# A change to a kernel

A Trainium2 kernel in raw Bass. Each change is traced through the code before it is run; then its result is given, and at the end why.

## The inputs

From the reference program:

~~~python
kernel_name = 'mk_seq_postln_d1_jaxref_r8_557d6e'
~~~

The reference program's inputs, by name, type and shape:

~~~text
L0_attn_x: float32 [8, 512, 128]
L0_attn_Wq: float32 [128, 128]
L0_attn_Wk: float32 [128, 64]
L0_attn_Wv: float32 [128, 64]
L0_attn_Wo: float32 [128, 128]
L0_attn_lambda_q1: float32 [4]
L0_attn_lambda_k1: float32 [4]
L0_attn_lambda_q2: float32 [4]
L0_attn_lambda_k2: float32 [4]
L0_attn_rms_w: float32 [8]
L0_ffn_router_w: float32 [128, 8]
L0_ffn_router_b: float32 [8]
L0_ffn_w1: float32 [8, 128, 1024]
L0_ffn_w2: float32 [8, 512, 128]
~~~

## The kernel

This version passes the check below. Parts that the changes do not touch are left out, as marked.

~~~python
import math
from contextlib import ExitStack
import numpy as np
import concourse.bass as bass
from concourse import mybir
F32 = mybir.dt.float32
BF16 = mybir.dt.bfloat16
U32 = mybir.dt.uint32
ALU = mybir.AluOpType
ACT = mybir.ActivationFunctionType
AX = mybir.AxisListType
B, T, E = 8, 512, 128
P = 128
H, KVH = 16, 8
HD = E // H // 2
NI = T // P
NX = 8
FFN = 512
NF = FFN // P
LAMBDA_INIT = 0.8 - 0.6 * math.exp(-0.3 * 12)
RMS_EPS, LN_EPS = 1e-6, 1e-5
MASKED = -1e30
Q_PART = [0, 0, 0, 1, 1, 2]
K_PART = [0, 1, 2, 0, 1, 0]
TERMS = len(Q_PART)
ROWS = TERMS * HD
MROWS = 3
VW = 2 * HD + 1
SUPER = KVH // 2
NS = B * SUPER
UNITS = ([("A", 0, c) for c in range(4)] + [("B", 0, c) for c in range(4)] + [("C", 0, c) for c in range(4)]
         + [("A", 1, c) for c in range(4)] + [("B", 1, c) for c in range(4)])
NU = len(UNITS)
GROUPS = [("A", 0, 0, 3), ("B", 0, 4, 7), ("C", 0, 8, 11), ("A", 1, 12, 15), ("C", 1, 8, 11), ("B", 1, 16, 19)]
NG = len(GROUPS)
LAST_GROUP = [0] * 4 + [1] * 4 + [4] * 4 + [3] * 4 + [5] * 4
PV_AT = {7: 0, 11: 1, 15: 2, 19: 3}
PV_TAIL_AT = {1: 4, 3: 5}
SLOT = 256
NSLOT = B * T // SLOT + NX - 1
NTILE = B * T // P
MISC = []
for _p in range(SUPER):
    MISC += [(_p, 1, "sel0"), (_p, 4, "turn_max"), (_p, 9, "sel1")]
MISC += [(0, 12, "q"), (0, 15, "q_swap"), (1, 12, "k"), (1, 15, "k_swap"), (3, 12, "v"),
         (2, 18, "turn_attn"), (3, 6, "wo"), (3, 15, "turn_x1"), (3, 18, "router")]
MISC.sort(key=lambda m: m[:2])
PREP = ["q", "q_swap", "k", "k_swap", "v"]
POST = ["turn_attn", "wo", "turn_x1", "router"]
def back(u):
    return u - 3 if u >= 3 else (-2, -1, -3)[u]
def on(b, p, lag):
    return not isinstance(b, int) or 0 <= SUPER * b + p - lag < NS
def used(b, p, name):
    if not isinstance(b, int):
        return True
    if name in PREP:
        return b + 1 < B
    if name in POST:
        return b >= 1
    return on(b, p, 1 if name == "turn_max" else 3)
def uses_before(b, p, name):
    n = len(PREP)
    whole = b if isinstance(b, int) else 1
    for i in range(whole):
        n += sum(used(i, m[0], m[2]) for m in MISC)
    if not isinstance(b, int):
        n = n + (b - 1) * len(MISC)
    for m in MISC:
        if (m[0], m[2]) == (p, name):
            return n
        n = n + (1 if used(b, m[0], m[2]) else 0)
    raise KeyError(name)
TOTAL_MISC = len(PREP) + sum(used(i, m[0], m[2]) for i in range(B + 1) for m in MISC)
def misc_at(b, p, u):
    return [m[2] for m in MISC if m[:2] == (p, u) and used(b, p, m[2])]
def build(nc, xT, x, wq, wqs, wk, wks, wv, wo, lam, rms, router_w, router_b, w12, c_rope, c_ident, c_mask,
          c_sel, c_tri, c_iota, c_one, out):
    with ExitStack() as ctx:
        def sb(name, shape, dt=F32):
            return ctx.enter_context(nc.sbuf_tensor(name, shape, dt))
        def bank(name, width=512):
            return ctx.enter_context(nc.psum_tensor(name, [P, width], F32))
        def sem(name):
            return ctx.enter_context(nc.semaphore(name))
        qk_parts = nc.dram_tensor("qk_parts", (B, 2, TERMS, 4, HD, KVH, T), BF16).ap()
        max_rows = nc.dram_tensor("max_rows", (NS, 3, 4, 2 * NI, P), BF16).ap()
        x_sorted = nc.dram_tensor("x_sorted", (NSLOT * SLOT, E), F32).ap()
        y_sorted = nc.dram_tensor("y_sorted", (NSLOT * SLOT, E), F32).ap()
# ... lines 90 to 106 left out
        rw_s = sb("rw_s", [P, NX])
        rb_s = sb("rb_s", [P, NX])
        half = sb("half", [P, NI])
        eps = sb("eps", [P, 1])
        xt_s = sb("xt_s", [P, T])
        rot1 = sb("rot1", [P, T])
        rot2 = sb("rot2", [P, T])
        rot = sb("rot", [P, T])
        rest = sb("rest", [P, T])
        parts = sb("parts", [P, 2, 3, T], BF16)
# ... lines 117 to 130 left out
        dif = sb("dif", [P, KVH, NI, 2, 2 * HD])
        sq = sb("sq", [P, KVH * NI * 2, 2 * HD])
        ss = sb("ss", [P, KVH * NI * 2])
        rln = sb("rln", [P, KVH * NI * 2])
        rg = sb("rg", [P, KVH * NI * 2])
        nv = sb("nv", [P, KVH * NI * 2])
        ny = sb("ny", [P, KVH * NI * 2])
        rinv = sb("rinv", [P, KVH * NI * 2])
# ... lines 139 to 141 left out
        res = sb("res", [P, NI, E])
        bst = sb("bst", [P, NI, 6])
        bag = sb("bag", [P, NI, 2])
        vare = sb("vare", [P, NI])
        rstd = sb("rstd", [P, NI])
        x1 = sb("x1", [P, NI, E])
        x1t = sb("x1t", [P, T])
        x1_all = sb("x1_all", [P, NTILE, E])
        logit = sb("logit", [P, NTILE, NX])
# ... lines 151 to 179 left out
        s_half = sem("s_half")
        s_vzero = sem("s_vzero")
        s_lam = sem("s_lam")
        s_lexp = sem("s_lexp")
        s_won = sem("s_won")
        s_split = sem("s_split")
        s_written = [sem("s_written_q"), sem("s_written_k")]
        s_vnew = sem("s_vnew")
        s_vaug = sem("s_vaug")
        s_qk = [sem(f"s_qk{i}") for i in range(SUPER)]
# ... lines 190 to 201 left out
        s_rl = sem("s_rl")
        s_post = sem("s_post")
        s_ss = sem("s_ss")
        s_guess = sem("s_guess")
        s_newton = sem("s_newton")
        s_bn = sem("s_bn")
        s_x1 = sem("s_x1")
        s_x1st = sem("s_x1st")
# ... lines 210 to 235 left out
        def iterations(eng, body):
            body(0)
            with eng.Fori(1, B - 1) as b:
                body(b)
            body(B - 1)
            body(B)
        def wait(eng, s, n):
            if not isinstance(n, int) or n > 0:
                eng.wait_ge(s, n)
# ... lines 245 to 250 left out
        ALL_CONST = 16 * len(consts)
        ones_of = [(ka[32 * c + ROWS:32 * c + ROWS + MROWS, c, :, :].rearrange("p k t -> p (k t)"), c_one[0:MROWS])
                   for c in range(4)]
        @block.sync
        def _(sp):
            def write_parts(bn, a):
                wait(sp, s_split, 10 * bn + 5 * a + 5)
                for term, part in enumerate((Q_PART, K_PART)[a]):
                    sp.dma_start(qk_parts[bn, a, term].rearrange("c d k t -> (c d k) t"),
                                 parts[:, a, part, :]).then_inc(s_written[a], 16)
            def load_slot(bn, q):
                if q == 0:
                    for a in range(2):
                        wait(sp, s_written[a], 16 * TERMS * (bn + 1))
                for c in range(4):
                    sp.dma_start(qa[32 * c + ROWS:32 * c + ROWS + MROWS, 2 * q:2 * q + 2, :]
                                 .rearrange("p k t -> p (k t)"), c_one[MROWS:, 0:2 * T]).then_inc(s_qk[q], 16)
                    for a, dst in enumerate((qa, ka[:, c])):
                        sp.dma_start(dst[32 * c:32 * c + ROWS, 2 * q:2 * q + 2, :].rearrange("p k t -> p (k t)"),
                                     qk_parts[bn, a, :, c, :, 2 * q:2 * q + 2, :].rearrange("r d k t -> r d (k t)"))\
                            .then_inc(s_qk[q], 16)
# ... lines 272 to 291 left out
            def body(b):
                for p in range(SUPER):
                    nxt = 4 * b + p + 1
                    if isinstance(b, int):
                        load = SUPER <= nxt < NS
                    else:
                        load = True
                    if load:
                        wait(sp, s_st, NU * (nxt - SUPER + 1))
                        load_slot(b + (p + 1) // SUPER, (p + 1) % SUPER)
                    if on(b, p, 1):
                        s = 4 * b + p - 1
                        q = (p + 3) % SUPER
                        wait(sp, s_free, uses_before(b, p, "turn_max") + 1)
                        sp.dma_start(max_rows[s].rearrange("k c i t -> (k c i) t"), mturn[:, :]).then_inc(s_mw, 16)
                        wait(sp, s_mw, 16 * (s + 1))
                        for c in range(4):
                            sp.dma_start(qa[32 * c + ROWS:32 * c + ROWS + MROWS, 2 * q:2 * q + 2, :]
                                         .rearrange("p k t -> p (k t)"),
                                         max_rows[s, :, c].rearrange("k i t -> k (i t)")).then_inc(s_mrow[q], 16)
                    if used(b, 0, "q") and p in (1, 2):
                        write_parts(b + 1, p - 1)
                    if p == 3 and (not isinstance(b, int) or b + 2 < B):
                        wait(sp, s_free, uses_before(b, 3, "v") + 1)
                        sp.dma_start(xt_s[:, :], xT[:, bass.ds((b + 2) * T, T)]).then_inc(s_xt, 16)
                    if p == 3 and used(b, 3, "wo"):
                        bb = b - 1
                        wait(sp, s_free, uses_before(b, 3, "wo") + 1)
                        if not isinstance(b, int) or b < B:
                            sp.dma_start(xn[:, :, :], x[bass.ds(b * T, T), :].rearrange("(i p) d -> p i d", p=P))\
                                .then_inc(s_xn, 16)
                        wait(sp, s_post, 10 * bb + 10)
                        sp.dma_start(x1_all[:, bass.ds(bb * NI, NI), :], x1[:, :, :]).then_inc(s_x1st, 16)
            body(0)
            with sp.Fori(1, B - 2) as b:
# ... lines 327 to 350 left out
        def _(pe):
            def misc_wait(b, p, name):
                n = name if isinstance(name, int) else uses_before(b, p, name)
                wait(pe, s_free, n)
# ... lines 355 to 372 left out
                def q(kv, i):
                    return qa[:, kv, i * P:(i + 1) * P]
# ... lines 375 to 401 left out
                def k(kv, j):
                    return ka[:, c, kv, j * P:(j + 1) * P]
# ... lines 404 to 432 left out
            def uses(b, p, u):
                for name in misc_at(b, p, u):
# ... lines 435 to 447 left out
                        m = pe.transpose(misc[0:96, 0:P // 2].bitcast(BF16),
                                         msplit[:, :, :, :].rearrange("p k c i -> p (k c i)"), ident_b[:, :])
                    elif name == "turn_attn":
                        wait(pe, s_post, 10 * (b - 1) + 4)
                        for i in range(NI):
                            m = pe.transpose(misc[:, i * P:(i + 1) * P],
                                             dn[:, i, :, :, :].rearrange("p k r v -> p (k r v)"), ident[:, :])
                    elif name == "wo":
                        for i in range(NI):
                            m = pe.matmul(misc[:, i * P:(i + 1) * P], dt_s[:, i * P:(i + 1) * P], wo_n[:, :],
                                          start=True, stop=True)
                    elif name == "turn_x1":
                        wait(pe, s_post, 10 * (b - 1) + 10)
                        for i in range(NI):
                            m = pe.transpose(misc[:, i * P:(i + 1) * P], x1[:, i, :], ident[:, :])
                    elif name == "router":
# ... lines 464 to 472 left out
            def body(b):
                for p in range(SUPER):
                    for u in range(NU):
                        if on(b, p, 0):
                            nat(b, p, u)
                        if on(b, p, 2):
                            st(b, p, u)
                            if u in PV_AT:
                                pv((4 * b + p - 2, (p + 2) % SUPER), PV_AT[u], p == 2, b)
                        if on(b, p, 3) and u in PV_TAIL_AT:
                            pv((4 * b + p - 3, (p + 1) % SUPER), PV_TAIL_AT[u], False, None)
                        uses(b, p, u)
# ... lines 485 to 489 left out
            def turn_x(k, j, par):
                wait(pe, s_xs[par], 16 * (k + 1))
                wait(pe, s_xst, j)
                for a in range(SLOT // P):
                    m = pe.transpose(banks[4][:, a * P:(a + 1) * P], xs[:, par, a, :], ident[:, :])
                m.then_inc(s_xturn, 1)
            def hidden(k, j, par):
                wait(pe, s_xst, j + 1)
                wait(pe, s_wg[par], 16 * (k + 1))
                for f in range(NF):
                    wait(pe, s_u, NF * (j - 1) + f + 1)
                    for h in range(2):
                        m = pe.matmul(banks[f][:, h * SLOT:(h + 1) * SLOT],
                                      wbuf[:, par, h * FFN + f * P:h * FFN + (f + 1) * P], xst[:, par, :],
                                      start=h == 0, stop=True, skip_group_check=h == 1)
                    m.then_inc(s_h, 1)
            def down(j, par):
                wait(pe, s_u, NF * (j + 1))
                wait(pe, s_ycopy, j - 1)
                for a in range(SLOT // P):
                    for f in range(NF):
                        m = pe.matmul(banks[5 + par][:, a * P:(a + 1) * P], u_s[:, par, f, a * P:(a + 1) * P],
                                      wbuf[:, par, 2 * FFN + f * P:2 * FFN + (f + 1) * P],
                                      start=f == 0, stop=f == NF - 1)
                m.then_inc(s_y, 1)
# ... lines 515 to 518 left out
            def pair(k):
                hidden(k, 2 * k + 1, 1)
                down(2 * k, 0)
                turn_x(k + 1, 2 * k + 2, 0)
                hidden(k + 1, 2 * k + 2, 0)
                down(2 * k + 1, 1)
# ... lines 525 to 532 left out
        def _(act):
            act.wait_ge(s_lam, 2)
            nc.scalar.activation(lam_d[:, 2:4], lam_d[:, 0:2], ACT.Exp).then_inc(s_lexp, 1)
            def exp(b, p, u):
                s = 4 * b + p - 2
                wait(act, s_st, NU * s + u + 1)
                wait(act, s_pv, NG * (s - 1) + LAST_GROUP[u] + 1)
                nc.scalar.activation(prob[:, u, :], st_b[u % 3][:, :], ACT.Exp).then_inc(s_exp, 1)
            def take_v(n):
                act.wait_ge(s_misc, n + 1)
                nc.scalar.activation(v_new[:, :, :, :].rearrange("p i k v -> p (i k v)"), misc[:, 0:256],
                                     ACT.Copy).then_inc(s_free, 1)
            def take(b, p, u):
                for name in misc_at(b, p, u):
                    if name not in ("sel0", "sel1", "turn_max", "turn_attn", "turn_x1", "v"):
                        continue
                    n = uses_before(b, p, name)
                    if name == "v":
                        wait(act, s_vaug, b + 1)
                        take_v(n)
                        continue
                    if name == "turn_max":
                        wait(act, s_mw, 16 * (4 * b + p - 1))
                    if name in ("sel0", "sel1"):
                        s = 4 * b + p - 3
                        q = (p + 1) % SUPER
                        if q == 0 and name == "sel0":
                            wait(act, s_post, 10 * (b - 1) + 1)
                        wait(act, s_misc, n + 1)
                        nc.scalar.activation(on_s[:, 2 * q + int(name[3]), :, :, :]
                                             .rearrange("p i c v -> p (i c v)"), misc[:, 0:NI * 4 * VW],
                                             ACT.Copy).then_inc(s_free, 1)
                        continue
                    wait(act, s_misc, n + 1)
                    if name == "turn_max":
                        dst, src = mturn[:, :], misc[0:96, 0:P // 2].bitcast(BF16)
                    elif name == "turn_attn":
                        dst, src = dt_s[:, :], misc[:, :]
                    else:
                        dst, src = x1t[:, :], misc[:, :]
                    nc.scalar.activation(dst, src, ACT.Copy).then_inc(s_free, 1)
            def take_ot(s, kk):
                wait(act, s_pv, NG * s + (3 if kk == 0 else 6))
                nc.scalar.activation(ot[:, kk, :], pv_b[:, :], ACT.Copy).then_inc(s_ot, 1)
            take_v(4)
            def body(b):
                for p in range(SUPER):
                    for u in range(NU):
                        if on(b, p, 2):
                            exp(b, p, u)
                            if u == 17:
                                take_ot(4 * b + p - 2, 0)
                        if on(b, p, 3) and u == 5:
                            take_ot(4 * b + p - 3, 1)
                        if u:
                            take(b, p, u - 1)
                        if used(b, p, "wo") and (p, u) == (2, 14):
                            bb = b - 1
                            wait(act, s_ss, bb + 1)
                            wait(act, s_half, 2)
                            nc.scalar.activation(rln[:, :], ss[:, :], ACT.Ln, bias=eps[:, 0:1]).then_inc(s_guess, 1)
                            wait(act, s_guess, 2 * bb + 1)
                            nc.scalar.activation(rg[:, :], rln[:, :], ACT.Exp, scale=-0.5).then_inc(s_guess, 1)
            iterations(act, body)
            act.wait_ge(s_route, 2)
            nc.scalar.activation(rt["e"][:, :, :].rearrange("p n e -> p (n e)"),
                                 rt["d"][:, :, :].rearrange("p n e -> p (n e)"), ACT.Exp).then_inc(s_rexp, 1)
            def slot(j):
                for f in range(NF):
                    wait(act, s_h, NF * j + f + 1)
                    wait(act, s_u, NF * (j - 1) + f + 1)
                    nc.scalar.activation(sa[:, f, :], banks[f][:, 0:SLOT], ACT.Silu).then_inc(s_silu, 1)
            def take_y(j, par):
                wait(act, s_y, j + 1)
                nc.scalar.activation(ys[:, par, :, :].rearrange("p a d -> p (a d)"), banks[5 + par][:, 0:SLOT],
                                     ACT.Copy).then_inc(s_ycopy, 1)
# ... lines 609 to 620 left out
        def _(pool):
            def pwait(s, n):
                wait(pool, s, n)
                if not isinstance(n, int):
                    pool.nop(nofuse=True)
            pool.memset(ka[:, 2:4].rearrange("p c k t -> p (c k t)").bitcast(F32), 0.0).then_inc(s_clear, 1)
            pool.memset(half[:, :], -0.5).then_inc(s_half, 1)
            pool.memset(eps[:, :], 2 * HD * RMS_EPS).then_inc(s_half, 1)
            pool.memset(v_aug[:, :, :, :].rearrange("p i k v -> p (i k v)"), 0.0).then_inc(s_vzero, 1)
            pool.wait_ge(s_vzero, 1)
            pool.memset(v_aug[:, :, :, 2 * HD:VW].rearrange("p i k v -> p (i k) v"), 1.0).then_inc(s_vzero, 1)
            def split(bn, a, n_free):
                n = 10 * bn + 5 * a
                pwait(s_free, n_free)
                pwait(s_split, n)
                nc.gpsimd.tensor_tensor(rot[:, :], rot1[:, :], rot2[:, :], ALU.add).then_inc(s_split, 1)
                pwait(s_written[a], 16 * TERMS * bn)
                pwait(s_split, n + 1)
                nc.gpsimd.tensor_copy(parts[:, a, 0, :], rot[:, :]).then_inc(s_split, 1)
                pwait(s_split, n + 2)
                nc.gpsimd.tensor_tensor(rest[:, :], rot[:, :], parts[:, a, 0, :], ALU.subtract).then_inc(s_split, 1)
                pwait(s_split, n + 3)
                nc.gpsimd.tensor_copy(parts[:, a, 1, :], rest[:, :]).then_inc(s_split, 1)
                pwait(s_split, n + 4)
                nc.gpsimd.tensor_tensor(parts[:, a, 2, :], rest[:, :], parts[:, a, 1, :], ALU.subtract)\
                    .then_inc(s_split, 1)
            def mask(b, p, u):
                kind = UNITS[u][0]
                s = 4 * b + p - 2
                pwait(s_exp, NU * s + u + 1)
                if kind == "A":
                    v, pattern = prob[:, u, 0:P], [[1, P]]
                elif kind == "B":
                    v = prob[:, u, :].rearrange("p (n t) -> p n t", t=P)[:, 0:4:3, :]
                    pattern = [[0, 2], [1, P]]
                else:
                    v = prob[:, u, :].rearrange("p (n t) -> p n t", t=P)[:, 0:4:2, :]
                    pattern = [[0, 2], [1, P]]
                nc.gpsimd.affine_select(out=v, in_=v, compare_op=ALU.is_ge, fill=0.0, base=0, pattern=pattern,
                                        channel_multiplier=-1).then_inc(s_masked, 1)
            def negate(b, p):
                s = 4 * b + p - 1
                par = (p + 1) % 2
                n = 6 * s
                src = mr[:, par]
                pwait(s_max, (NU + 1) * (s + 1))
                pwait(s_neg, n)
                nc.gpsimd.tensor_scalar(mneg[:, :, 0:2], src[:, :, 0:5:4], -1.0, None, ALU.mult).then_inc(s_neg, 1)
                nc.gpsimd.tensor_scalar(mneg[:, :, 2:4], src[:, :, 5:7], -1.0, None, ALU.mult).then_inc(s_neg, 1)
                pwait(s_mw, 16 * s)
                pwait(s_neg, n + 2)
                nc.gpsimd.tensor_copy(msplit[:, 0], mneg[:, :, :]).then_inc(s_neg, 1)
                pwait(s_neg, n + 3)
                nc.gpsimd.tensor_tensor(mrest[:, :, :], mneg[:, :, :], msplit[:, 0], ALU.subtract).then_inc(s_neg, 1)
                pwait(s_neg, n + 4)
                nc.gpsimd.tensor_copy(msplit[:, 1], mrest[:, :, :]).then_inc(s_neg, 1)
                pwait(s_neg, n + 5)
                nc.gpsimd.tensor_tensor(msplit[:, 2], mrest[:, :, :], msplit[:, 1], ALU.subtract)\
                    .then_inc(s_neg, 1)
            NG4 = KVH * NI * 2
            def subtract(bb):
                n = 10 * bb
                pwait(s_rl, 2 * bb + 2)
                pwait(s_post, n)
                nc.gpsimd.tensor_tensor(at[:, :, :],
                                        on_s[:, :, :, :, :].rearrange("p k i c v -> p (k i c) v")[:, :, 0:2 * HD],
                                        rl[:, :, :, :].rearrange("p k i c -> p (k i c)").unsqueeze(2)
                                        .to_broadcast([P, 2 * NG4, 2 * HD]), ALU.mult).then_inc(s_post, 1)
                pwait(s_post, n + 1)
                pair = at[:, :, :].rearrange("p (n j) v -> p n j v", j=2)
                nc.gpsimd.tensor_tensor(dif[:, :, :, :, :].rearrange("p k i r v -> p (k i r) v"),
                                        pair[:, :, 0, :], pair[:, :, 1, :], ALU.add)\
                    .then_inc(s_post, 1)
                pwait(s_post, n + 2)
                flat = dif[:, :, :, :, :].rearrange("p k i r v -> p (k i r) v")
                nc.gpsimd.tensor_tensor(sq[:, :, :], flat, flat, ALU.mult).then_inc(s_post, 1)
            def rms_norm(bb):
                n = 10 * bb + 3
                pwait(s_newton, 4 * (bb + 1))
                pwait(s_post, n)
                nc.gpsimd.tensor_tensor(dn[:, :, :, :, :].rearrange("p i k r v -> p k i r v"), dif[:, :, :, :, :],
                                        rinv[:, :].rearrange("p (k i r) -> p k i r", k=KVH, i=NI).unsqueeze(4)
                                        .to_broadcast([P, KVH, NI, 2, 2 * HD]), ALU.mult)\
                    .then_inc(s_post, 1)
            def layer_norm(bb):
                n = 10 * bb + 4
                pwait(s_bn, 8 * bb + 8)
                pwait(s_post, n)
                nc.gpsimd.tensor_scalar(vare[:, :], bag[:, :, 1], LN_EPS, None, ALU.add).then_inc(s_post, 1)
                pwait(s_post, n + 1)
                nc.gpsimd.tensor_tensor(rstd[:, :], vare[:, :], half[:, 0:NI], ALU.pow).then_inc(s_post, 1)
                pwait(s_x1st, 16 * bb)
                for i in range(NI):
                    pwait(s_post, n + 2)
                    nc.gpsimd.tensor_scalar(x1[:, i, :], res[:, i, :], bag[:, i, 0:1], rstd[:, i:i + 1],
                                            ALU.subtract, ALU.mult).then_inc(s_post, 1)
            pool.wait_ge(s_half, 2)
            for a in range(2):
                split(0, a, 2 * a + 2)
            def body(b):
                for p in range(SUPER):
                    for u in range(NU):
                        if on(b, p, 2):
                            mask(b, p, u)
                        if u == 2 and on(b, p, 1):
                            negate(b, p)
                        if u == 17 and p < 2 and used(b, p, "q"):
                            split(b + 1, p, uses_before(b, p, ("q_swap", "k_swap")[p]) + 1)
                        if p == 2 and u == 5 and (not isinstance(b, int) or b < B):
                            pwait(s_free, v_free(b))
                            if isinstance(b, int):
                                wait(pool, s_pv, NG * 4 * b)
                            else:
                                pwait(s_pv, NG * 4 * b)
                            if isinstance(b, int) and b == 0:
                                pool.wait_ge(s_vzero, 2)
                            nc.gpsimd.tensor_copy(v_aug[:, :, :, 0:2 * HD].rearrange("p i k v -> p (i k) v"),
                                                  v_new[:, :, :, :].rearrange("p i k v -> p (i k) v"))\
                                .then_inc(s_vaug, 1)
                        if used(b, p, "wo"):
                            if (p, u) == (2, 12):
                                subtract(b - 1)
                            if (p, u) == (2, 16):
                                rms_norm(b - 1)
                            if (p, u) == (3, 9):
                                layer_norm(b - 1)
            def v_free(b):
                if isinstance(b, int) and b == 0:
                    return len(PREP)
                return uses_before(b - 1, 3, "v") + 1
# ... lines 751 to 776 left out
        def _(dve):
            V = nc.vector
# ... lines 779 to 790 left out
            dve.wait_ge(s_lam, 4)
            V.tensor_scalar(wo_n[:, :], wo_s[:, :], rms_c[:, 0:1], None, ALU.mult).then_inc(s_won, 1)
            def rotate(name, n, bn):
                k = PREP.index(name)
                wait(dve, s_split, 10 * bn + 5 * (k // 2) - 4)
                wait(dve, s_misc, n + 1)
                V.tensor_tensor((rot1, rot2)[k % 2][:, :], misc[:, :], rope[:, k, :], ALU.mult)\
                    .then_inc(s_free, 1)
            def row_max(b, p, u):
                kind, kk, c = UNITS[u]
                s = 4 * b + p
                bk = nat_b[u % 3]
                dst = mr[:, p % 2]
                if u == 0:
                    wait(dve, s_neg, 6 * (s - 2) + 2)
                wait(dve, s_nat, NU * s + u + 1)
                if kind == "A":
                    o, i = dst[:, 2 * c + kk, 6:7], bk[:, :]
                elif kind == "B":
                    o, i = dst[:, 2 * c + kk, 0:4], bk[:, :].rearrange("p (n t) -> p n t", t=P)
                else:
                    o, i = dst[:, 2 * c:2 * c + 2, 4], bk[:, :].rearrange("p (n t) -> p n t", n=2)
                V.tensor_reduce(o, i, AX.X, ALU.max).then_inc(s_max, 1)
                if u == NU - 1:
                    wait(dve, s_max, (NU + 1) * s + NU)
                    V.tensor_reduce(dst[:, :, 5:6], dst[:, :, 1:4], AX.X, ALU.max).then_inc(s_max, 1)
            def take(b, p, u):
                for name in misc_at(b, p, u):
                    if name not in ("q", "q_swap", "k", "k_swap", "wo", "router"):
                        continue
                    n = uses_before(b, p, name)
                    if name == "wo":
                        bb = b - 1
                        wait(dve, s_xn, 16 * (bb + 1))
                        wait(dve, s_post, 10 * bb)
                        wait(dve, s_misc, n + 1)
                        V.tensor_tensor(res[:, :, :], misc[:, :].rearrange("p (i d) -> p i d", i=NI), xn[:, :, :],
                                        ALU.add).then_inc(s_free, 1)
                        wait(dve, s_free, n + 1)
                        for i in range(NI):
                            V.bn_stats(bst[:, i, :], res[:, i, :]).then_inc(s_bn, 1)
                        wait(dve, s_bn, 8 * bb + 4)
                        dve.nop(nofuse=True)
                        for i in range(NI):
                            V.bn_aggr(bag[:, i, :], bst[:, i, :]).then_inc(s_bn, 1)
                    elif name == "router":
                        wait(dve, s_misc, n + 1)
                        V.tensor_tensor(logit[:, bass.ds((b - 1) * NI, NI), :],
                                        misc[:, 0:NI * NX].rearrange("p (i e) -> p i e", i=NI),
                                        rb_s[:, :].unsqueeze(1).to_broadcast([P, NI, NX]), ALU.add)\
                            .then_inc(s_free, 1)
                    else:
                        rotate(name, n, b + 1)
            for n, name in enumerate(PREP[:4]):
                rotate(name, n, 0)
            def body(b):
                for p in range(SUPER):
                    for u in range(NU):
                        if on(b, p, 0):
                            row_max(b, p, u)
                        if u:
                            take(b, p, u - 1)
                        if used(b, p, "wo"):
                            bb = b - 1
                            if (p, u) == (2, 11):
                                wait(dve, s_free, uses_before(b, 2, "sel1") + 1)
                                V.reciprocal(rl[:, :, :, :], on_s[:, :, :, :, 2 * HD]).then_inc(s_rl, 1)
                                wait(dve, s_rl, 2 * bb + 1)
                                second = rl[:, :, :, :].rearrange("p k i (r j) -> p (k i r) j", j=2)[:, :, 1]
                                V.tensor_scalar(second, second, lam_n[:, 0:1], None, ALU.mult).then_inc(s_rl, 1)
                            if (p, u) == (2, 13):
                                wait(dve, s_post, 10 * bb + 3)
                                V.tensor_reduce(ss[:, :], sq[:, :, :], AX.X, ALU.add).then_inc(s_ss, 1)
                            if (p, u) == (2, 15):
                                n = 4 * bb
                                wait(dve, s_ss, bb + 1)
                                wait(dve, s_newton, n)
                                V.tensor_scalar(nv[:, :], ss[:, :], 2 * HD * RMS_EPS, -0.5, ALU.add, ALU.mult)\
                                    .then_inc(s_newton, 1)
                                wait(dve, s_guess, 2 * bb + 2)
                                V.tensor_tensor(ny[:, :], rg[:, :], rg[:, :], ALU.mult).then_inc(s_newton, 1)
                                wait(dve, s_newton, n + 2)
                                V.tensor_tensor(ny[:, :], ny[:, :], nv[:, :], ALU.mult).then_inc(s_newton, 1)
                                wait(dve, s_newton, n + 3)
                                V.scalar_tensor_tensor(rinv[:, :], ny[:, :], 1.5, rg[:, :], ALU.add, ALU.mult)\
                                    .then_inc(s_newton, 1)
            iterations(dve, body)
            E_, D_ = rt, [P, NTILE, NX]
            count = [0]
            def step(ins):
                count[0] += 1
                ins.then_inc(s_route, 1)
                dve.wait_ge(s_route, count[0])
            io_k, io_j = iota[:, 0:16], iota[:, 16:16 + NSLOT]
            io_e, io_p = iota[:, 16 + NSLOT:16 + NSLOT + NX], iota[:, 16 + NSLOT + NX:17 + NSLOT + NX]
            def over(a, shape, axis):
                return a.unsqueeze(axis).to_broadcast(shape)
# ... lines 888 to 930 left out
            def take_x(j, par):
                wait(dve, s_xturn, j + 1)
                wait(dve, s_h, NF * (j - 1))
                V.tensor_copy(xst[:, par, :], banks[4][:, 0:SLOT]).then_inc(s_xst, 1)
            def gate(j, par):
                for f in range(NF):
                    wait(dve, s_silu, NF * j + f + 1)
                    if f == 0:
                        wait(dve, s_y, j - 1)
                    V.tensor_tensor(u_s[:, par, f, :], sa[:, f, :], banks[f][:, SLOT:2 * SLOT], ALU.mult)\
                        .then_inc(s_u, 1)
# ... lines 942 to 970 left out
            def scale(g):
                dve.wait_ge(s_rs2, g + 1)
                for n in range(4 * g, 4 * g + 4):
                    V.tensor_scalar(yg[:, n, :], yg[:, n, :], bag2[:, n, 0:1], rstd2[:, n:n + 1], ALU.subtract,
                                    ALU.mult).then_inc(s_fin, 1)
# ... lines 976 to 980 left out
def kernel(L0_attn_x, L0_attn_Wq, L0_attn_Wk, L0_attn_Wv, L0_attn_Wo, L0_attn_lambda_q1, L0_attn_lambda_k1,
# ... lines 982 to 990 left out
    q_swap = (((2 * kv + r) * 2 + j) * HD + (d ^ 2)).ravel()
    k_col = ((kv * 2 + j) * HD + d).ravel()
    k_swap = ((kv * 2 + j) * HD + (d ^ 2)).ravel()
# ... lines 994 to 999 left out
    scale = HD ** -0.5
# ... lines 1001 to 1005 left out
    before = (np.arange(P)[:, None] < np.arange(P)[None, :]).astype(f)
# ... lines 1007 to 1009 left out
    arrays = {
# ... lines 1011 to 1014 left out
        "rms": np.tile(np.asarray(L0_attn_rms_w), H)[:, None],
# ... lines 1016 to 1025 left out
    args = [nc.dram_tensor(k, v.shape, mybir.dt.from_np(v.dtype), kind="ExternalInput").ap()
            for k, v in arrays.items()]
    args.append(nc.dram_tensor("out_dram", (B * T, E), F32, kind="ExternalOutput").ap())
# ... lines 1029 to 1032 left out
~~~

## The check

Each version is built for the chip and then run in the instruction-level simulator with its race detector on. The run must end, and the outputs must be finite and agree with the reference within bounds. A version can fail by a data race, a semaphore race, a deadlock, NaN or inf, wrong values, a read of memory that it has not written, or a refusal by the build. The simulator fills memory that was never written with NaN and refuses most reads of bytes that still belong to an earlier tile.

## Change 1, to the kernel above

~~~diff
--- before.py
+++ after.py
@@ -6,6 +6,7 @@
 F32 = mybir.dt.float32
 BF16 = mybir.dt.bfloat16
 U32 = mybir.dt.uint32
+I32 = mybir.dt.int32
 ALU = mybir.AluOpType
 ACT = mybir.ActivationFunctionType
 AX = mybir.AxisListType
@@ -36,14 +37,15 @@
 LAST_GROUP = [0] * 4 + [1] * 4 + [4] * 4 + [3] * 4 + [5] * 4
 PV_AT = {7: 0, 11: 1, 15: 2, 19: 3}
 PV_TAIL_AT = {1: 4, 3: 5}
+NEWTON = 12
 SLOT = 256
 NSLOT = B * T // SLOT + NX - 1
 NTILE = B * T // P
 MISC = []
 for _p in range(SUPER):
-    MISC += [(_p, 1, "sel0"), (_p, 4, "turn_max"), (_p, 9, "sel1")]
-MISC += [(0, 12, "q"), (0, 15, "q_swap"), (1, 12, "k"), (1, 15, "k_swap"), (3, 12, "v"),
-         (2, 18, "turn_attn"), (3, 6, "wo"), (3, 15, "turn_x1"), (3, 18, "router")]
+    MISC += [(_p, 1, "sel0"), (_p, 4, "turn_max"), (_p, 10, "sel1")]
+MISC += [(0, 13, "q"), (0, 16, "q_swap"), (1, 13, "k"), (1, 16, "k_swap"), (3, 13, "v"),
+         (3, 6, "turn_attn"), (3, 8, "wo"), (3, 16, "turn_x1"), (3, 19, "router")]
 MISC.sort(key=lambda m: m[:2])
 PREP = ["q", "q_swap", "k", "k_swap", "v"]
 POST = ["turn_attn", "wo", "turn_x1", "router"]
@@ -107,7 +109,6 @@
         rw_s = sb("rw_s", [P, NX])
         rb_s = sb("rb_s", [P, NX])
         half = sb("half", [P, NI])
-        eps = sb("eps", [P, 1])
         xt_s = sb("xt_s", [P, T])
         rot1 = sb("rot1", [P, T])
         rot2 = sb("rot2", [P, T])
@@ -131,8 +132,7 @@
         dif = sb("dif", [P, KVH, NI, 2, 2 * HD])
         sq = sb("sq", [P, KVH * NI * 2, 2 * HD])
         ss = sb("ss", [P, KVH * NI * 2])
-        rln = sb("rln", [P, KVH * NI * 2])
-        rg = sb("rg", [P, KVH * NI * 2])
+        nint = sb("nint", [P, KVH * NI * 2], I32)
         nv = sb("nv", [P, KVH * NI * 2])
         ny = sb("ny", [P, KVH * NI * 2])
         rinv = sb("rinv", [P, KVH * NI * 2])
@@ -144,6 +144,7 @@
         bag = sb("bag", [P, NI, 2])
         vare = sb("vare", [P, NI])
         rstd = sb("rstd", [P, NI])
+        shift = sb("shift", [P, NI])
         x1 = sb("x1", [P, NI, E])
         x1t = sb("x1t", [P, T])
         x1_all = sb("x1_all", [P, NTILE, E])
@@ -183,6 +184,7 @@
         s_lexp = sem("s_lexp")
         s_won = sem("s_won")
         s_split = sem("s_split")
+        s_part = sem("s_part")
         s_written = [sem("s_written_q"), sem("s_written_k")]
         s_vnew = sem("s_vnew")
         s_vaug = sem("s_vaug")
@@ -202,7 +204,6 @@
         s_rl = sem("s_rl")
         s_post = sem("s_post")
         s_ss = sem("s_ss")
-        s_guess = sem("s_guess")
         s_newton = sem("s_newton")
         s_bn = sem("s_bn")
         s_x1 = sem("s_x1")
@@ -254,7 +255,7 @@
         @block.sync
         def _(sp):
             def write_parts(bn, a):
-                wait(sp, s_split, 10 * bn + 5 * a + 5)
+                wait(sp, s_split, 6 * bn + 3 * a + 3)
                 for term, part in enumerate((Q_PART, K_PART)[a]):
                     sp.dma_start(qk_parts[bn, a, term].rearrange("c d k t -> (c d k) t"),
                                  parts[:, a, part, :]).then_inc(s_written[a], 16)
@@ -320,7 +321,7 @@
                         if not isinstance(b, int) or b < B:
                             sp.dma_start(xn[:, :, :], x[bass.ds(b * T, T), :].rearrange("(i p) d -> p i d", p=P))\
                                 .then_inc(s_xn, 16)
-                        wait(sp, s_post, 10 * bb + 10)
+                        wait(sp, s_x1, 4 * bb + 4)
                         sp.dma_start(x1_all[:, bass.ds(bb * NI, NI), :], x1[:, :, :]).then_inc(s_x1st, 16)
             body(0)
             with sp.Fori(1, B - 2) as b:
@@ -448,7 +449,7 @@
                         m = pe.transpose(misc[0:96, 0:P // 2].bitcast(BF16),
                                          msplit[:, :, :, :].rearrange("p k c i -> p (k c i)"), ident_b[:, :])
                     elif name == "turn_attn":
-                        wait(pe, s_post, 10 * (b - 1) + 4)
+                        wait(pe, s_post, 7 * (b - 1) + 4)
                         for i in range(NI):
                             m = pe.transpose(misc[:, i * P:(i + 1) * P],
                                              dn[:, i, :, :, :].rearrange("p k r v -> p (k r v)"), ident[:, :])
@@ -457,7 +458,7 @@
                             m = pe.matmul(misc[:, i * P:(i + 1) * P], dt_s[:, i * P:(i + 1) * P], wo_n[:, :],
                                           start=True, stop=True)
                     elif name == "turn_x1":
-                        wait(pe, s_post, 10 * (b - 1) + 10)
+                        wait(pe, s_x1, 4 * (b - 1) + 4)
                         for i in range(NI):
                             m = pe.transpose(misc[:, i * P:(i + 1) * P], x1[:, i, :], ident[:, :])
                     elif name == "router":
@@ -557,7 +558,7 @@
                         s = 4 * b + p - 3
                         q = (p + 1) % SUPER
                         if q == 0 and name == "sel0":
-                            wait(act, s_post, 10 * (b - 1) + 1)
+                            wait(act, s_post, 7 * (b - 1) + 1)
                         wait(act, s_misc, n + 1)
                         nc.scalar.activation(on_s[:, 2 * q + int(name[3]), :, :, :]
                                              .rearrange("p i c v -> p (i c v)"), misc[:, 0:NI * 4 * VW],
@@ -574,6 +575,13 @@
             def take_ot(s, kk):
                 wait(act, s_pv, NG * s + (3 if kk == 0 else 6))
                 nc.scalar.activation(ot[:, kk, :], pv_b[:, :], ACT.Copy).then_inc(s_ot, 1)
+            def part(bn, a, k):
+                wait(act, s_split, 6 * bn + 3 * a + k + 1)
+                wait(act, s_written[a], 16 * TERMS * bn)
+                nc.scalar.activation(parts[:, a, k, :], (rot, rest)[k][:, :], ACT.Copy).then_inc(s_part, 1)
+            for a in range(2):
+                part(0, a, 0)
+                part(0, a, 1)
             take_v(4)
             def body(b):
                 for p in range(SUPER):
@@ -586,13 +594,15 @@
                             take_ot(4 * b + p - 3, 1)
                         if u:
                             take(b, p, u - 1)
-                        if used(b, p, "wo") and (p, u) == (2, 14):
+                        if used(b, p, "q") and p in (1, 2) and u in (1, 5):
+                            part(b + 1, p - 1, u // 5)
+                        if used(b, p, "wo") and (p, u) == (3, 13):
                             bb = b - 1
-                            wait(act, s_ss, bb + 1)
-                            wait(act, s_half, 2)
-                            nc.scalar.activation(rln[:, :], ss[:, :], ACT.Ln, bias=eps[:, 0:1]).then_inc(s_guess, 1)
-                            wait(act, s_guess, 2 * bb + 1)
-                            nc.scalar.activation(rg[:, :], rln[:, :], ACT.Exp, scale=-0.5).then_inc(s_guess, 1)
+                            wait(act, s_post, 7 * bb + 7)
+                            wait(act, s_x1st, 16 * bb)
+                            for i in range(NI):
+                                nc.scalar.activation(x1[:, i, :], res[:, i, :], ACT.Identity, bias=shift[:, i:i + 1],
+                                                     scale=rstd[:, i:i + 1]).then_inc(s_x1, 1)
             iterations(act, body)
             act.wait_ge(s_route, 2)
             nc.scalar.activation(rt["e"][:, :, :].rearrange("p n e -> p (n e)"),
@@ -625,25 +635,23 @@
                     pool.nop(nofuse=True)
             pool.memset(ka[:, 2:4].rearrange("p c k t -> p (c k t)").bitcast(F32), 0.0).then_inc(s_clear, 1)
             pool.memset(half[:, :], -0.5).then_inc(s_half, 1)
-            pool.memset(eps[:, :], 2 * HD * RMS_EPS).then_inc(s_half, 1)
             pool.memset(v_aug[:, :, :, :].rearrange("p i k v -> p (i k v)"), 0.0).then_inc(s_vzero, 1)
             pool.wait_ge(s_vzero, 1)
             pool.memset(v_aug[:, :, :, 2 * HD:VW].rearrange("p i k v -> p (i k) v"), 1.0).then_inc(s_vzero, 1)
-            def split(bn, a, n_free):
-                n = 10 * bn + 5 * a
+            def add(bn, a, n_free):
                 pwait(s_free, n_free)
-                pwait(s_split, n)
+                pwait(s_split, 6 * bn + 3 * a)
                 nc.gpsimd.tensor_tensor(rot[:, :], rot1[:, :], rot2[:, :], ALU.add).then_inc(s_split, 1)
-                pwait(s_written[a], 16 * TERMS * bn)
-                pwait(s_split, n + 1)
-                nc.gpsimd.tensor_copy(parts[:, a, 0, :], rot[:, :]).then_inc(s_split, 1)
-                pwait(s_split, n + 2)
-                nc.gpsimd.tensor_tensor(rest[:, :], rot[:, :], parts[:, a, 0, :], ALU.subtract).then_inc(s_split, 1)
-                pwait(s_split, n + 3)
-                nc.gpsimd.tensor_copy(parts[:, a, 1, :], rest[:, :]).then_inc(s_split, 1)
-                pwait(s_split, n + 4)
-                nc.gpsimd.tensor_tensor(parts[:, a, 2, :], rest[:, :], parts[:, a, 1, :], ALU.subtract)\
-                    .then_inc(s_split, 1)
+            def rest_of(bn, a, k):
+                pwait(s_part, 4 * bn + 2 * a + k + 1)
+                pwait(s_split, 6 * bn + 3 * a + k + 1)
+                if k == 0:
+                    nc.gpsimd.tensor_tensor(rest[:, :], rot[:, :], parts[:, a, 0, :], ALU.subtract)\
+                        .then_inc(s_split, 1)
+                else:
+                    pwait(s_written[a], 16 * TERMS * bn)
+                    nc.gpsimd.tensor_tensor(parts[:, a, 2, :], rest[:, :], parts[:, a, 1, :], ALU.subtract)\
+                        .then_inc(s_split, 1)
             def mask(b, p, u):
                 kind = UNITS[u][0]
                 s = 4 * b + p - 2
@@ -678,54 +686,58 @@
                 nc.gpsimd.tensor_tensor(msplit[:, 2], mrest[:, :, :], msplit[:, 1], ALU.subtract)\
                     .then_inc(s_neg, 1)
             NG4 = KVH * NI * 2
-            def subtract(bb):
-                n = 10 * bb
+            def over_total(bb):
                 pwait(s_rl, 2 * bb + 2)
-                pwait(s_post, n)
+                pwait(s_post, 7 * bb)
                 nc.gpsimd.tensor_tensor(at[:, :, :],
                                         on_s[:, :, :, :, :].rearrange("p k i c v -> p (k i c) v")[:, :, 0:2 * HD],
                                         rl[:, :, :, :].rearrange("p k i c -> p (k i c)").unsqueeze(2)
                                         .to_broadcast([P, 2 * NG4, 2 * HD]), ALU.mult).then_inc(s_post, 1)
-                pwait(s_post, n + 1)
+            def difference(bb):
+                pwait(s_post, 7 * bb + 1)
                 pair = at[:, :, :].rearrange("p (n j) v -> p n j v", j=2)
                 nc.gpsimd.tensor_tensor(dif[:, :, :, :, :].rearrange("p k i r v -> p (k i r) v"),
-                                        pair[:, :, 0, :], pair[:, :, 1, :], ALU.add)\
-                    .then_inc(s_post, 1)
-                pwait(s_post, n + 2)
+                                        pair[:, :, 0, :], pair[:, :, 1, :], ALU.add).then_inc(s_post, 1)
+            def square(bb):
+                pwait(s_post, 7 * bb + 2)
                 flat = dif[:, :, :, :, :].rearrange("p k i r v -> p (k i r) v")
                 nc.gpsimd.tensor_tensor(sq[:, :, :], flat, flat, ALU.mult).then_inc(s_post, 1)
             def rms_norm(bb):
-                n = 10 * bb + 3
-                pwait(s_newton, 4 * (bb + 1))
-                pwait(s_post, n)
+                pwait(s_newton, NEWTON * (bb + 1))
+                pwait(s_post, 7 * bb + 3)
                 nc.gpsimd.tensor_tensor(dn[:, :, :, :, :].rearrange("p i k r v -> p k i r v"), dif[:, :, :, :, :],
                                         rinv[:, :].rearrange("p (k i r) -> p k i r", k=KVH, i=NI).unsqueeze(4)
-                                        .to_broadcast([P, KVH, NI, 2, 2 * HD]), ALU.mult)\
-                    .then_inc(s_post, 1)
+                                        .to_broadcast([P, KVH, NI, 2, 2 * HD]), ALU.mult).then_inc(s_post, 1)
             def layer_norm(bb):
-                n = 10 * bb + 4
+                n = 7 * bb + 4
                 pwait(s_bn, 8 * bb + 8)
                 pwait(s_post, n)
+                pwait(s_x1, 4 * bb)
                 nc.gpsimd.tensor_scalar(vare[:, :], bag[:, :, 1], LN_EPS, None, ALU.add).then_inc(s_post, 1)
                 pwait(s_post, n + 1)
                 nc.gpsimd.tensor_tensor(rstd[:, :], vare[:, :], half[:, 0:NI], ALU.pow).then_inc(s_post, 1)
-                pwait(s_x1st, 16 * bb)
+                pwait(s_post, n + 2)
                 for i in range(NI):
-                    pwait(s_post, n + 2)
-                    nc.gpsimd.tensor_scalar(x1[:, i, :], res[:, i, :], bag[:, i, 0:1], rstd[:, i:i + 1],
-                                            ALU.subtract, ALU.mult).then_inc(s_post, 1)
-            pool.wait_ge(s_half, 2)
+                    m = nc.gpsimd.tensor_scalar(shift[:, i:i + 1], bag[:, i, 0:1], rstd[:, i:i + 1], -1.0, ALU.mult,
+                                                ALU.mult)
+                m.then_inc(s_post, 1)
+            pool.wait_ge(s_half, 1)
             for a in range(2):
-                split(0, a, 2 * a + 2)
+                add(0, a, 2 * a + 2)
+                rest_of(0, a, 0)
+                rest_of(0, a, 1)
             def body(b):
                 for p in range(SUPER):
                     for u in range(NU):
                         if on(b, p, 2):
                             mask(b, p, u)
-                        if u == 2 and on(b, p, 1):
+                        if u == 0 and on(b, p, 1):
                             negate(b, p)
-                        if u == 17 and p < 2 and used(b, p, "q"):
-                            split(b + 1, p, uses_before(b, p, ("q_swap", "k_swap")[p]) + 1)
+                        if used(b, p, "q"):
+                            if u == 18 and p < 2:
+                                add(b + 1, p, uses_before(b, p, ("q_swap", "k_swap")[p]) + 1)
+                            if u in (3, 7) and p in (1, 2):
+                                rest_of(b + 1, p - 1, u // 7)
                         if p == 2 and u == 5 and (not isinstance(b, int) or b < B):
                             pwait(s_free, v_free(b))
                             if isinstance(b, int):
@@ -739,10 +751,14 @@
                                 .then_inc(s_vaug, 1)
                         if used(b, p, "wo"):
                             if (p, u) == (2, 12):
-                                subtract(b - 1)
+                                over_total(b - 1)
+                            if (p, u) == (2, 14):
+                                difference(b - 1)
                             if (p, u) == (2, 16):
+                                square(b - 1)
+                            if (p, u) == (3, 3):
                                 rms_norm(b - 1)
-                            if (p, u) == (3, 9):
+                            if (p, u) == (3, 11):
                                 layer_norm(b - 1)
             def v_free(b):
                 if isinstance(b, int) and b == 0:
@@ -792,10 +808,27 @@
             V.tensor_scalar(wo_n[:, :], wo_s[:, :], rms_c[:, 0:1], None, ALU.mult).then_inc(s_won, 1)
             def rotate(name, n, bn):
                 k = PREP.index(name)
-                wait(dve, s_split, 10 * bn + 5 * (k // 2) - 4)
+                wait(dve, s_split, 6 * bn + 3 * (k // 2) - 2)
                 wait(dve, s_misc, n + 1)
                 V.tensor_tensor((rot1, rot2)[k % 2][:, :], misc[:, :], rope[:, k, :], ALU.mult)\
                     .then_inc(s_free, 1)
+            def inverse_root(bb):
+                n = NEWTON * bb
+                def step(k, ins):
+                    ins.then_inc(s_newton, 1)
+                    if k < NEWTON - 1:
+                        wait(dve, s_newton, n + k + 1)
+                wait(dve, s_ss, bb + 1)
+                wait(dve, s_newton, n)
+                step(0, V.tensor_scalar(nv[:, :], ss[:, :], 2 * HD * RMS_EPS, None, ALU.add))
+                step(1, V.tensor_scalar(nint[:, :], nv[:, :].bitcast(I32), 1, None, ALU.logical_shift_right))
+                step(2, V.tensor_scalar(rinv[:, :].bitcast(I32), nint[:, :], -1.0, float(0x5F3759DF), ALU.mult, ALU.add))
+                k = 3
+                for _ in range(3):
+                    step(k, V.scalar_tensor_tensor(ny[:, :], rinv[:, :], -0.5, rinv[:, :], ALU.mult, ALU.mult))
+                    step(k + 1, V.tensor_tensor(ny[:, :], ny[:, :], nv[:, :], ALU.mult))
+                    step(k + 2, V.scalar_tensor_tensor(rinv[:, :], ny[:, :], 1.5, rinv[:, :], ALU.add, ALU.mult))
+                    k += 3
             def row_max(b, p, u):
                 kind, kk, c = UNITS[u]
                 s = 4 * b + p
@@ -822,7 +855,7 @@
                     if name == "wo":
                         bb = b - 1
                         wait(dve, s_xn, 16 * (bb + 1))
-                        wait(dve, s_post, 10 * bb)
+                        wait(dve, s_x1, 4 * bb)
                         wait(dve, s_misc, n + 1)
                         V.tensor_tensor(res[:, :, :], misc[:, :].rearrange("p (i d) -> p i d", i=NI), xn[:, :, :],
                                         ALU.add).then_inc(s_free, 1)
@@ -852,28 +885,17 @@
                             take(b, p, u - 1)
                         if used(b, p, "wo"):
                             bb = b - 1
-                            if (p, u) == (2, 11):
+                            if (p, u) == (2, 12):
                                 wait(dve, s_free, uses_before(b, 2, "sel1") + 1)
                                 V.reciprocal(rl[:, :, :, :], on_s[:, :, :, :, 2 * HD]).then_inc(s_rl, 1)
                                 wait(dve, s_rl, 2 * bb + 1)
                                 second = rl[:, :, :, :].rearrange("p k i (r j) -> p (k i r) j", j=2)[:, :, 1]
                                 V.tensor_scalar(second, second, lam_n[:, 0:1], None, ALU.mult).then_inc(s_rl, 1)
-                            if (p, u) == (2, 13):
-                                wait(dve, s_post, 10 * bb + 3)
+                            if (p, u) == (2, 18):
+                                wait(dve, s_post, 7 * bb + 3)
                                 V.tensor_reduce(ss[:, :], sq[:, :, :], AX.X, ALU.add).then_inc(s_ss, 1)
-                            if (p, u) == (2, 15):
-                                n = 4 * bb
-                                wait(dve, s_ss, bb + 1)
-                                wait(dve, s_newton, n)
-                                V.tensor_scalar(nv[:, :], ss[:, :], 2 * HD * RMS_EPS, -0.5, ALU.add, ALU.mult)\
-                                    .then_inc(s_newton, 1)
-                                wait(dve, s_guess, 2 * bb + 2)
-                                V.tensor_tensor(ny[:, :], rg[:, :], rg[:, :], ALU.mult).then_inc(s_newton, 1)
-                                wait(dve, s_newton, n + 2)
-                                V.tensor_tensor(ny[:, :], ny[:, :], nv[:, :], ALU.mult).then_inc(s_newton, 1)
-                                wait(dve, s_newton, n + 3)
-                                V.scalar_tensor_tensor(rinv[:, :], ny[:, :], 1.5, rg[:, :], ALU.add, ALU.mult)\
-                                    .then_inc(s_newton, 1)
+                            if (p, u) == (3, 1):
+                                inverse_root(bb)
             iterations(dve, body)
             E_, D_ = rt, [P, NTILE, NX]
             count = [0]
~~~

### Trace

1. The diff, hunk by hunk.
 - `I32` and `NEWTON = 12` are added. MISC moves: sel1 9→10, q/k 12→13, the swaps 15→16, v 12→13, turn_attn (2,18)→(3,6), wo (3,6)→(3,8), turn_x1 15→16, router (3,18)→(3,19).
 - `eps`, `rln`, `rg` and `s_guess` go; `nint` (I32), `shift` and `s_part` come.
 - sync: `write_parts` uses 6 per batch on s_split; the x1 store waits on `s_x1`.
 - PE: turn_attn uses 7 per batch on s_post; turn_x1 waits on s_x1.
 - ACT: sel0 uses 7 per batch; `part` copies rot/rest into parts; the Ln/Exp guess goes; x1 is written by Identity at (3,13).
 - Pool: `split` becomes `add` and `rest_of`; `subtract` becomes three functions; `layer_norm` ends in shift; negate moves to u 0.
 - DVE: rotate waits change; `inverse_root` runs at (3,1); rl moves to (2,12), ss to (2,18).

2. The split chain. For bn=1, a=0: Pool `add` at (0,18) takes s_split to 7. ACT `part` k=0 at (1,1) waits for 7 and takes s_part to 5. Pool `rest_of` k=0 at (1,3) waits s_part 5 and s_split 7, and gives 8. ACT k=1 at (1,5) waits for 8; Pool k=1 at (1,7) gives 9. `write_parts(1, 0)` waits 6+0+3 = 9. For a=1: 10, 11, 12, and the wait is 12. For bn=0 the prologue runs the same chain with 1..6. Can rot be overwritten early? `add` waits `6 * bn + 3 * a`, which is the last rest_of, and that waited on both parts. Closed by `pwait(s_split, 6 * bn + 3 * a)`.

3. rotate. For q of bn=1 the wait is 6-2 = 4, which is `add(0, 1)`; for k it is 7, `add(1, 0)`. Both are the last reader of rot1 and rot2, so those writes are guarded.

4. parts against the DMAs. ACT waits `s_written[a]` for 16·6·bn before writing parts 0 and 1; Pool waits the same before part 2. Each value is a full count of all earlier transfers of that a. Closed.

5. s_post at 7 per batch: over_total 1, difference 2, square 3, rms_norm 4, vare 5, rstd 6, shift 7. ACT waits `7 * bb + 7`; turn_attn waits +4; DVE's ss waits +3. The four shift instructions carry one increment, on the last. Could an earlier column be read before all eight cores land it? Each core takes its own 16 partitions and works in order through its share, and the last instruction's increment comes when all cores have finished. The count closes.

6. x1 by Identity: scale rstd and bias shift = -mean·rstd give (res-mean)·rstd. s_x1 reaches 4·bb+4, matching PE and sync. The overwrite of x1 waits `s_x1st`, 16·bb. PE's earlier read of x1 lies behind an s_misc/s_free chain. Reuse of shift and rstd waits `pwait(s_x1, 4 * bb)`. s_x1 already existed; any use of it in the left-out lines is unseen.

7. inverse_root. The twelve steps are 0, 1, 2 and three rounds of three, so the last value is 12·bb+12, as `rms_norm` wants. Bits of nv shifted right by one, then 0x5F3759DF minus that in fp32, lose some low bits, since the Trainium skill says Vector integers are exact only below 2^24; the guess is about as good, and three rounds of y(1.5-0.5·n·y²) repair it. The shift runs on raw bits, where an immediate is a raw pattern, so 1 is meant as an integer. Each step waits for the one before, which the skill requires on this engine. nint, nv and ny are written before they are read.

8. s_half now counts 1, and Pool's wait is 1. The removed ACT wait for 2 goes with its block. No printed line still asks for 2.

9. The MISC moves. Each entry needs a PE producer in `uses(b, p, u)` and a consumer that increments s_free. PE calls `uses` for every u in `range(NU)`. The consumers call:
 `if u:`
 `take(b, p, u - 1)`
 UNITS has five groups of four, so NU = 20 and u runs 0..19. take therefore sees 0..18. Which entries sit at 19? Formerly none: router was at 18, taken at u=19. Now router is `(3, 19, "router")`.

10. Is there a trailing take for 19? DVE's body ends with `if (p, u) == (3, 1): inverse_root(bb)` and is followed at once by `iterations(dve, body)`. There is no call with NU-1, and the next p starts with u=0, which skips take. The argument p also never refers back to p-1. In DVE's `take`, the router branch is the only printed writer of logit and the only printed s_free increment for that use. ACT's take does not list router. So the router is never consumed.

11. The counts. Router is first used at b=1 (`name in POST` needs b >= 1). `uses_before` counts it in both the integer and the loop form. Through b=0 the counts agree: 5 prologue uses, then sel, turn_max, q, k and v as scheduled. Let n be the count before sel0 at (b=2, p=0, u=1), so n includes router of b=1. All consumers together leave s_free at n-1. `misc_wait` does `wait(pe, s_free, n)`, with n from `uses_before`. Whether `uses` calls it for each name lies in a left-out line, but the printed sync line is enough as well: `wait(sp, s_free, uses_before(b, p, "turn_max") + 1)` at b=2, p=0 counts router, sel0 and turn_max.

12. Could some later use make up the missing count? With PE held at sel0 no later misc use is produced, ACT waits s_misc n+1, and s_free stays at n-1. Were PE not held there, q's take at (0,14) could lift s_free by one only by letting a wrong use satisfy a wait, and the deficit grows by one each batch. In the last batch, b=8, no q, k or v follows, so the wait before x1's store, `uses_before(8, 3, "wo") + 1`, is seven short with only sel1, turn_x1 and router after it. It can never be met.

13. Other places, briefly. negate at u=0 waits for DVE's previous p, which does not need this p's Pool work. turn_attn at (3,6) follows rms_norm at (3,3); wo at (3,8) follows ACT's take of turn_attn, and layer_norm at (3,11) follows wo's bn_aggr.

14. Weighing. The split, layer-norm and root chains hold on the printed lines. The router use at u=19 is produced but never taken, on every schedule, and its missing s_free increment stalls the next use of misc in batch 2. The logits would also stay unwritten, but the final read comes after the stall. The forecast is a hang.

Verdict before the run: it deadlocks (chance of passing: 3 in 100).

### Result

The version deadlocked.

~~~text
DeadlockException: Deadlock detected!
simulate(): machine quiescent with 6 timeline(s) still parked — deadlock:
  Core 0: PE waits for ACT, ACT waits for PE.
  The program has branches, so an instruction said to be still to come may never run.
  Core 0: PE is stuck at I-8334 (FusedRegOps, just before kernel.py:445): s_free (Sem132) is 35 and must be >= 36. ACT I-4219 (Activation, kernel.py:563) adds 1 on each pass of its loop, and ACT is stuck in that loop at I-4210; 44 more instructions would add to it.
  Core 0: ACT is stuck at I-4210 (EventSemaphore, just before kernel.py:541): s_st (Sem126) is 122 and must be >= 123. PE I-1494 (Matmult, kernel.py:406) adds 1 on each pass of its loop, and PE is stuck in that loop at I-8334; 199 more instructions would add to it.
  Core 0: DVE is stuck at I-7117 (TensorReduce, kernel.py:846): s_nat (Sem118) is 162 and must be >= 163. PE I-1483 (Matmult, kernel.py:378) adds 1 on each pass of its loop, and PE is stuck in that loop at I-8334; 159 more instructions would add to it.
  Core 0: PL is stuck at I-5590 (EventSemaphore, just before kernel.py:667): s_exp (Sem127) is 122 and must be >= 123. ACT I-4201 (Activation, kernel.py:541) adds 1 on each pass of its loop, and ACT is stuck in that loop at I-4210; 199 more instructions would add to it.
  Core 0: SP is stuck at I-8270 (FusedRegOps, just before kernel.py:307): s_free (Sem132) is 35 and must be >= 38. ACT I-4219 (Activation, kernel.py:563) adds 1 on each pass of its loop, and ACT is stuck in that loop at I-4210; 44 more instructions would add to it.
~~~

## Trying a fix

Steps 9 to 11 found it. PE's I-8334 is sel0 of b=2: `uses_before` gives 5+10+21 = 36, while s_free is 35. SP's 38 adds sel0 and turn_max. DVE must take u=19; a trailing `take` keeps the new schedule, and ACT's names have no entry there.

~~~diff
--- before.py
+++ after.py
@@ -897,4 +897,5 @@
                             if (p, u) == (3, 1):
                                 inverse_root(bb)
+                    take(b, p, NU - 1)
             iterations(dve, body)
             E_, D_ = rt, [P, NTILE, NX]
~~~

The added call gives router of each batch its logit write and its s_free increment, so the count reaches 36 before sel0 of b=2. DVE waits there only for PE's use at u=19, which needs no later DVE work, and for p below 3 the call emits nothing. The batch-1 chains already ran in the failing run. The left-out tail, and the accuracy of `inverse_root`, remain the risks. Chance of passing: 85 in 100.

The patched version passed the check.

The run confirms that a `take` of u=19 on DVE ends the deadlock, and that the outputs agree, `inverse_root` included; the patched version was not run on a chip. The patch cures the fault, adds no order beyond the missing use, and keeps router at 19. ACT's loop still takes no later than `take(b, p, u - 1)`, so an ACT entry moved to 19 would be lost: a latent gap, best mended with the same trailing call.

## Why change 1 failed

Every use that PE produces and `uses_before` counts needs one consumer that reaches its entry and increments `s_free`. The rule comes from the code's loops, whose takes run one u behind. Before the change the latest entry stood at 18, which u=19 takes. A chip would be harmed too (not run): an unsatisfiable semaphore wait hangs a kernel, as the Trainium skill says on hangs.

The trace in hindsight. The forecast was right. Steps 9 to 11 decided it, and they hold. Step 12 is false in "with only sel1, turn_x1 and router after it": at b=8, p=3 sel1 is unused, since 4·8+3-3 = 32 is not below NS = 32; its "seven short" recounts correctly (routers of b=1..7). Its "ACT waits s_misc n+1" is false too: at u=2 ACT runs `exp(b, p, u)` before `take(b, p, u - 1)`, and the message shows ACT stuck in that exp, so it never reaches the `s_misc` wait. Step 11 left the `misc_wait` call in `uses` to a left-out line; the message shows PE stuck on an `s_free` wait of that value. The trace named the unwritten logits as a second effect; the patched version writes them. Its pass also covers, for the simulator, step 6's unseen uses of `s_x1` and step 7's accuracy.

To carry over. When a schedule entry moves to the edge of a loop, check that every consumer's loop, here one that takes u - 1, still reaches it, and count its increments against the number the waits expect.
